# A change to a kernel

A Trainium2 kernel in raw Bass for eight cores. Each change is traced through the code before it is run; then its result is given, and at the end why.

## The inputs

From the reference program:

~~~python
kernel_name = 'mk_xattn_ffn_d4_seqx_r8_328d9b'
~~~

The reference program's inputs, by name, type and shape, before any split over the cores:

~~~text
x: float32 [32, 64, 128]
ctx_1024: float32 [32, 64, 128]
mask_BxS2_if0: int32 [32, 64]
L0_xattn_Wq: float32 [128, 128]
L0_xattn_bq: float32 [128]
L0_xattn_Wk: float32 [128, 128]
L0_xattn_bk: float32 [128]
L0_xattn_Wv: float32 [128, 128]
L0_xattn_bv: float32 [128]
L0_xattn_Wo: float32 [128, 128]
L0_xattn_bo: float32 [128]
L0_ffn_U1: float32 [128, 32]
L0_ffn_V1: float32 [32, 512]
L0_ffn_b1: float32 [512]
L0_ffn_U2: float32 [512, 32]
L0_ffn_V2: float32 [32, 128]
L0_ffn_b2: float32 [128]
L1_xattn_W_ih: float32 [512, 256]
L1_xattn_W_hh: float32 [512, 128]
L1_xattn_b_ih: float32 [512]
L1_xattn_b_hh: float32 [512]
L1_xattn_Wq: float32 [128, 128]
L1_xattn_Wout: float32 [128, 256]
L1_xattn_b_out: float32 [128]
L1_ffn_up: float32 [8, 256, 128]
L1_ffn_gate: float32 [8, 256, 128]
L1_ffn_down: float32 [8, 128, 256]
L1_ffn_router: float32 [8, 128]
L1_ffn_w_up_s: float32 [256, 128]
L1_ffn_w_gate_s: float32 [256, 128]
L1_ffn_w_down_s: float32 [128, 256]
L2_xattn_igate_kernel: float32 [384, 4]
L2_xattn_igate_bias: float32 [4]
L2_xattn_fgate_kernel: float32 [384, 4]
L2_xattn_fgate_bias: float32 [4]
L2_xattn_outnorm_scale: float32 [128]
L2_ffn_w1: float32 [512, 128]
L2_ffn_conv_w: float32 [512, 1, 3]
L2_ffn_conv_b: float32 [512]
L2_ffn_w2: float32 [128, 512]
L3_xattn_Wk: float32 [128, 128]
L3_xattn_bk: float32 [128]
L3_xattn_Wv: float32 [128, 128]
L3_xattn_bv: float32 [128]
L3_xattn_Wq: float32 [128, 128]
L3_xattn_bq: float32 [128]
L3_xattn_Woff: float32 [80, 128]
L3_xattn_boff: float32 [80]
L3_xattn_Wo: float32 [128, 128]
L3_xattn_bo: float32 [128]
L3_ffn_Wr: float32 [128, 8]
L3_ffn_rb: float32 [8]
L3_ffn_W1: float32 [8, 128, 256]
L3_ffn_W2: float32 [8, 256, 128]
L3_ffn_W3: float32 [8, 128, 256]
L3_ffn_Ws1: float32 [128, 256]
L3_ffn_Ws2: float32 [256, 128]
L3_ffn_Ws3: float32 [128, 256]
~~~

## The kernel

This version passes the check below. Parts that the changes do not touch are left out, as marked.

~~~python
import numpy as np
import concourse.bass as bass
import concourse.mybir as mybir
from concourse.bass_utils import run_bass_kernel_spmd
from contextlib import ExitStack
F32 = mybir.dt.float32
BF16 = mybir.dt.bfloat16
I32 = mybir.dt.int32
ALU = mybir.AluOpType
ACT = mybir.ActivationFunctionType
AX = mybir.AxisListType
NCORES = 8
# ... lines 13 to 40 left out
PACKS = {
    "first": [("ident", 128, 128), ("centre", 128, 128), ("mean", 128, 128), ("x", 128, TOK), ("cT", 128, TOK)],
# ... lines 43 to 61 left out
def build(nc, w, mask, out):
    ctx = ExitStack()
    with ctx:
        def sb(name, shape, dt=F32):
            return ctx.enter_context(nc.sbuf_tensor(name, shape, dt))
        def sem(name):
            return ctx.enter_context(nc.semaphore(name))
        ps = ctx.enter_context(nc.psum_tensor("ps", [128, 8, 512], F32))
        v, loaded = {}, {}
        tiles = {}
        for pack, parts in PACKS.items():
            tiles[pack] = sb("pack_" + pack, [128, sum(c for _, _, c in parts)])
# ... lines 74 to 111 left out
        def ln_tensor(pe, h, n, src, cols, centre="centre", mean="mean"):
            nc.tensor.matmul(ps[:, LNB, 0:cols], v[centre], src, start=True, stop=True).then_inc(ln_centred, 1)
            yield h + 1
            nc.tensor.matmul(ps[:, LNB, 256:256 + cols], v[mean], ln_q[:, 0:cols], start=True, stop=True).wait_op(ln_squared, n + 1, GE).then_inc(ln_var, 1)
# ... lines 116 to 127 left out
        def drain(work):
            for _ in work:
# ... lines 130 to 148 left out
        a1_q8, a1_k8, a1_v8t = [early(GRP, R * 4) for _ in range(3)]
# ... lines 150 to 331 left out
        def early_tensor(pe, part):
            t0, t1 = RANGE_0[part]
            at = FIRST_ROUND[part]
            if part == 1:
                yield 0
                a1_project_rest(pe, 9)
                a1_project_rest(pe, 10)
                yield 1
                a1_project_rest(pe, 11)
            for h in ROUNDS[part]:
                yield at
                a1_scores(pe, h)
                if h == 0:
                    a1_project(pe, A1_ORDER.index(A1_V))
                a1_turn_values(pe, h)
                if h == 0:
                    l_pre_tensor(pe)
                    a1_project_rest(pe, 0)
                yield at + 3
                a1_turn_probs(pe, h)
                if h == 0:
                    a1_project_rest(pe, 1)
                yield at + 4
                a1_attend(pe, h)
                if h == 0:
                    a1_project_rest(pe, 2)
                    a1_project_rest(pe, 3)
                at += ROUND
            yield at
            a1_out(pe, part)
            if part == 0:
                a1_project_rest(pe, 4)
            for which in (1, 2):
                yield at + 1
                pe.wait_ge(x_done, done(part, which))
                yield from ln_tensor(pe, at + 1, 2 * part + which, x_bt[:, :, t0:t1], B * (t1 - t0))
                if part == 0:
                    a1_project_rest(pe, 3 + 2 * which)
                if which == 1:
                    yield from f2_tensor(pe, at + 3, part)
                    at += 6
        def early_vector(dve, part):
            t0, t1 = RANGE_0[part]
            n = B * (t1 - t0)
            at = FIRST_ROUND[part]
            if part == 1:
                yield 0
                a1_copy_rest(dve, 9, 10)
                yield 1
                a1_copy_rest(dve, 11)
            for h in ROUNDS[part]:
                yield at
                a1_shift(dve, h)
                if h == 0:
                    a1_copy_projected(dve, A1_ORDER.index(A1_V))
                    a1_sums(dve, h)
                    a1_normalise(nc.vector, h)
                    dve.wait_ge(v8_zeroed, 1)
                a1_values(dve, h)
                if h == 0:
                    l_pre_vector(dve)
                    a1_copy_rest(dve, 0, 1, 2, 3)
                else:
                    yield at + 1
                    a1_sums(dve, h)
                at += ROUND
            yield at
            a1_add(dve, part)
            if part == 0:
                a1_copy_rest(dve, 4)
            yield at + 2
            ln_vector(dve, 2 * part + 1, n, xn_bt[:, :, t0:t1])
            if part == 0:
                a1_copy_rest(dve, 5)
            yield from f2_vector(dve, at + 3, part)
            yield at + 8
            if part == 0:
                a1_copy_rest(dve, 6)
            ln_vector(dve, 2 * part + 2, n, xn_bt[:, :, t0:t1])
            if part == 0:
                a1_copy_rest(dve, 7, 8)
        def early_scalar(act, part):
            t0, t1 = RANGE_0[part]
            n = B * (t1 - t0)
            at = FIRST_ROUND[part]
            for h in ROUNDS[part]:
                yield at + 1
                a1_exps(act, h)
                yield at + 3
                a1_copy_probs(act, h)
                yield at + 4
                a1_copy_attended(act, h)
                at += ROUND
            yield from ln_scalar(act, at + 1, 2 * part + 1, n, eps_ln)
            yield from f2_scalar(act, at + 3, part)
            yield from ln_scalar(act, at + 7, 2 * part + 2, n, eps_ln)
        b6_th, b6_hq, b6_hqt = sb("b6_th", [128, FB * NB]), sb("b6_hq", [128, FF]), sb("b6_hqt", [128, FB * NB])
        GATES, SC = (0, 1), 2
        l_bias, l_rest = b6_th, b6_hq
# ... lines 431 to 436 stand in the diff
        l_cw = sb("l_cw", [128, 2, D])
        l_tt = sb("l_tt", [128, 5, 32])
        l_uv = sb("l_uv", [128, 2, 32])
        l_ct, l_ot = sb("l_ct", [128, 32]), sb("l_ot", [128, 32])
        l_tc = sb("l_tc", [128, B])
        l_hm = sb("l_hm", [128, B * B])
        l_h = l_hm[:, 0:B * B:B + 1]
        l_nmax, l_sum, l_rcp = sb("l_nmax", [128, 1]), sb("l_sum", [128, 1]), sb("l_rcp", [128, 1])
        l_p, l_pt = sb("l_p", [128, T + 1]), sb("l_pt", [128, T])
        l_hp, l_y, l_yt = sb("l_hp", [128, 32]), sb("l_y", [128, 32]), sb("l_yt", [128, 32])
        l_attn = sb("l_attn", [128, T, B])
        (l_setup, l_scaled, l_pre_ready, l_pre_copied, l_gates_ready, l_tanh_ready, l_uv_ready, l_cell_ready, l_ct_ready, l_tc_ready, l_h_ready, l_scored, l_hp_ready,
         l_max_ready, l_exp_ready, l_pt_ready, l_sum_ready, l_rcp_ready, l_ctx_ready, l_y_ready, l_yt_ready, l_attn_ready, l_hp_copied, l_zeroed) = [sem("l_" + s) for s in (
# ... lines 450 to 460 stand in the diff
            gate_of = lambda t, g: t[:, :, 32 * g:32 * g + 32]
            for ap, by in ((gate_of(w_x, 2), 2.0), (gate_of(w_a, 2), 2.0), (w_h[:, :, 0:64], 0.5), (gate_of(w_h, 3), 0.5), (v["wout_h"], 0.5)):
                nc.gpsimd.tensor_scalar(ap, ap, by, None, ALU.mult).then_inc(l_scaled, 1)
# ... lines 464 to 470 stand in the diff
                pstep(pool, nc.gpsimd.tensor_copy(l_bias16[row, :], l_part[row, :]))
                ins = nc.gpsimd.memset(l_ones16[row, :], 1.0)
                pstep(pool, ins)
                if k < 2:
                    pstep(pool, nc.gpsimd.tensor_copy(l_rest[:, :], l_part[:, :]))
                    pstep(pool, nc.gpsimd.tensor_tensor(l_bias[:, :], l_bias[:, :], l_rest[:, :], ALU.subtract))
            nc.gpsimd.engine_nop().then_inc(l_scaled, 1)
        def l_pre_tensor(pe):
            have(pe, "lstm")
            nc.tensor.matmul(ps[:, SC, 0:TOK], v["l_wq"], cT, start=True, stop=True).then_inc(l_pre_ready, 1)
            for k in range(2):
                for b in range(B):
                    keys = cT[:, T * b + 32 * k:T * b + 32 * k + 32]
                    mm = nc.tensor.matmul(ps[32 * b:32 * b + 32, GATES[1], cut(k, 128)], keys, v["wout_c"], start=True, stop=True)
            mm.then_inc(l_pre_ready, 1)
        def l_clear_tensor(pe):
            pe.wait_ge(a1_rest_copied, 7)
            pe.wait_ge(l_zeroed, 1)
            pe.wait_ge(l_setup, L_SETUP)
            for bank in GATES:
                nc.tensor.matmul(ps[:, bank, 0:192], l_zero16[:, 0:128], l_zero16[:, :], start=True, stop=True)
            nc.tensor.matmul(ps[:, SC, 256:257], v["mean"], l_pone[:, :], start=True, stop=True)
        l_pone = sb("l_pone", [128, 1])
        def l_pre_vector(dve):
            nc.vector.memset(l_pone[:, :], 1.0).then_inc(l_zeroed, 1)
            nc.vector.tensor_scalar(l_cq[:, :], ps[:, SC, 0:TOK], 0.5, None, ALU.mult).wait_op(l_pre_ready, 1, GE).then_inc(l_pre_copied, 1)
            nc.vector.tensor_copy(l_cw[:, :, :].rearrange("p a b -> p (a b)"), ps[:, GATES[1], 0:256]).wait_op(l_pre_ready, 2, GE).then_inc(l_pre_copied, 1)
        score = ps[:, SC, 0:T + 1]
        hpart = [ps[:, bank, 128:160] for bank in GATES]
        ctxt = [ps[:, bank, 160:192] for bank in GATES]
        total = ps[:, SC, 256:257]
        def gates_of(t):
            return ps[:, GATES[t % 2], 0:128]
        def l_gates_x(t):
            g = gates_of(t)
            for j in range(4):
                nc.tensor.matmul(g[32 * j:32 * j + B], xn[:, t:TOK:T], w_x[:, j, :], start=True, stop=False)
# ... lines 508 to 514 stand in the diff
                    mm = nc.tensor.matmul(g[32 * j:32 * j + B], l_attn[:, t - 1, :], w_a[:, j, :], start=False, stop=True)
                    if j == 0:
                        mm.wait_op(l_attn_ready, t, GE)
# ... lines 518 to 523 stand in the diff
            for j in range(B):
                mm = nc.tensor.matmul(score[32 * j:32 * j + B, 0:T], l_hm[:, cut(j, B)], l_cq[:, cut(j, T)], start=False, stop=True)
                if j == 0:
                    mm.wait_op(l_h_ready, t + 1, GE)
            mm.then_inc(l_scored, 1)
            for j in range(4):
                mm = nc.tensor.matmul(hpart[t % 2][32 * j:32 * j + B], l_h, v["wout_h"][:, cut(j, 32)], start=True, stop=True)
            mm.then_inc(l_hp_ready, 1)
            if t + 1 < T:
                g = gates_of(t + 1)
                for j in range(4):
                    nc.tensor.matmul(g[32 * j:32 * j + B], l_h, w_h[:, j, :], start=False, stop=False)
            meanwhile(3 * t + 1)
            for j in range(4):
                mm = nc.tensor.matmul(total[32 * j:32 * j + B], v["rowsel"], l_sum[:, :], start=True, stop=True)
                if j == 0:
                    mm.wait_op(l_exp_ready, t + 1, GE)
            mm.then_inc(l_sum_ready, 1)
            pe.wait_ge(l_hp_copied, t + 1)
            for k in range(2):
                for j in range(4):
                    mm = nc.tensor.matmul(ctxt[t % 2][32 * j:32 * j + B], l_pt[:, 32 * k:32 * k + B], l_cw[:, k, cut(j, 32)], start=k == 0, stop=k == 1)
# ... lines 546 to 552 stand in the diff
            nc.vector.transpose(l_ct[:, :], l_tt[:, 4, :]).wait_op(l_cell_ready, t + 1, GE).then_inc(l_ct_ready, 1)
            begin(nc.vector.transpose(l_ot[:, :], l_tt[:, 3, :]))
            dve.wait_ge(v_step, counts["v"])
            nc.vector.scalar_tensor_tensor(l_h, l_ot[:, 0:B], 1.0, l_tc[:, :], ALU.add, ALU.mult).wait_op(l_tc_ready, t + 1, GE).then_inc(l_h_ready, 1)
            nc.vector.tensor_reduce(l_nmax[:, :], score, AX.X, ALU.max, negate=True).wait_op(l_scored, t + 1, GE).then_inc(l_max_ready, 1)
            meanwhile(3 * t)
            nc.vector.transpose(l_pt[:, :], l_p[:, 0:T]).wait_op(l_exp_ready, t + 1, GE).then_inc(l_pt_ready, 1)
            nc.vector.reciprocal(l_rcp[:, :], total).wait_op(l_sum_ready, t + 1, GE).then_inc(l_rcp_ready, 1)
            meanwhile(3 * t + 1)
            dve.wait_ge(l_hp_copied, t + 1)
            dve.wait_ge(l_rcp_ready, t + 1)
            nc.vector.scalar_tensor_tensor(l_y[:, :], ctxt[t % 2], l_rcp[:, :], l_hp[:, :], ALU.mult, ALU.add).wait_op(l_ctx_ready, t + 1, GE).then_inc(l_y_ready, 1)
            nc.vector.transpose(l_yt[:, :], l_y[:, :]).wait_op(l_y_ready, t + 1, GE).then_inc(l_yt_ready, 1)
            meanwhile(3 * t + 2)
        def l_step_scalar(act, t, meanwhile):
            nc.scalar.activation(l_tt[:, 0:4, :].rearrange("p a b -> p (a b)"), gates_of(t), ACT.Tanh, scale=0.5).wait_op(l_gates_ready, t + 1, GE).then_inc(l_tanh_ready, 1)
            nc.scalar.activation(l_tc[:, :], l_ct[:, 0:B], ACT.Tanh, scale=0.5).wait_op(l_ct_ready, t + 1, GE).then_inc(l_tc_ready, 1)
            meanwhile(3 * t)
            nc.scalar.activation(l_p[:, :], score, ACT.Exp, bias=l_nmax[:, :], accum_out=l_sum[:, :]).wait_op(l_max_ready, t + 1, GE).then_inc(l_exp_ready, 1)
            nc.scalar.copy(l_hp[:, :], hpart[t % 2]).wait_op(l_hp_ready, t + 1, GE).then_inc(l_hp_copied, 1)
            meanwhile(3 * t + 1)
            nc.scalar.activation(l_attn[:, t, :], l_yt[:, 0:B], ACT.Tanh, bias=v["b_out"]).wait_op(l_yt_ready, t + 1, GE).then_inc(l_attn_ready, 1)
            meanwhile(3 * t + 2)
        GATE_BANK, UP_BANK, MIX_OUT = (4, 5), 6, 7
        mx_xn = sb("mx_xn", [128, RANGE_A[0][1] * B])
        NMAX = RANGE_A[0][1] * B
        mx_xw = [sb(f"mx_xw{k}", [128, NMAX]) for k in range(2)]
        mx_th = [sb(f"mx_th{k}", [128, KH * NMAX]) for k in range(2)]
        mx_hid = [sb(f"mx_hid{k}", [128, KH * NMAX]) for k in range(2)]
        mx_wtok = sb("mx_wtok", [128, PAIRS, PICK_PARTS * E], BF16)
        mx_ident = sb("mx_ident", [128, 128], BF16)
        mx_wrow = sb("mx_wrow", [PICK_PARTS * E, NMAX], BF16)
        mx_pick = {1: sb("mx_pick1", [E, E, 128], BF16), PICK_PARTS: sb("mx_pick3", [PICK_PARTS * E, E, 128], BF16)}
        (mx_routed, mx_weights, mx_turned, mx_wrow_ready, mx_spread, mx_xw_ready, mx_gate_ready, mx_up_ready, mx_tanh_ready, mx_product, mx_hid_ready,
         mx_down, mx_picked) = [sem("mx_" + s) for s in ("routed", "weights", "turned", "wrow_ready", "spread", "xw_ready", "gate_ready", "up_ready", "tanh_ready",
                                                         "product", "hid_ready", "down", "picked")]
        ROUTE = 4
        ITEMS = [E] + list(range(E))
        m_logits, m_biased, m_cand, m_hot1, m_hot2, m_w, m_r = [sb("m_" + k, [128, PAIRS, E]) for k in ("logits", "biased", "cand", "hot1", "hot2", "w", "r")]
        m_best = sb("m_best", [128, PAIRS])
        m_l = sb("m_l", [128, 2, PAIRS])
        m_shifted, m_exp_ready = sem("m_shifted"), sem("m_exp_ready")
        def mx_picks_gpsimd(pool):
            pick3 = mx_pick[PICK_PARTS]
            pstep(pool, nc.gpsimd.tensor_copy(mx_ident[:, :], ident))
            nc.gpsimd.tensor_copy(mx_pick[1][:, :, :], spread(ident[0:E, 0:E], 2, 128)).then_inc(mx_picked, 1)
            rows = PICK_PARTS * E
            pstep(pool, nc.gpsimd.tensor_copy(pick3[:, :, :], spread(ident[0:rows, 0:E], 2, 128)))
            for part in range(1, PICK_PARTS):
                pstep(pool, nc.gpsimd.tensor_tensor(pick3[:, :, :], pick3[:, :, :], spread(ident[0:rows, cut(part, E)], 2, 128), ALU.add))
            nc.gpsimd.engine_nop().then_inc(mx_picked, 1)
        def mx_sizes(c, second):
            if second:
                return 1, NB, 2 * c + 1
            a0, a1 = RANGE_A[c]
            return PAIRS, 2 * (a1 - a0), 2 * c
        def mx_banks(c):
            return ((UP_BANK,), (LNB,)) if c == 0 else ((UP_BANK, 0), (LNB, 1))
        def mx_tensor(pe, h, c, second):
            tiles_, size, n = mx_sizes(c, second)
            up_bank, spread_bank = mx_banks(c)
            ahead = len(up_bank)
            cols = tiles_ * size
            parts = PICK_PARTS if second else 1
            s = "2" if second else "1"
            have(pe, "moe" + s)
            pe.wait_ge(mx_picked, 2)
            nln = ln_index(c, 5 if second else 0)
            pe.wait_ge(ln_done, nln + 1)
            for i in range(tiles_):
                mm = nc.tensor.matmul(ps[0:size, LNB, cut(i, E)], mx_xn[:, cut(i, size)], v["router" + s], start=True, stop=True)
            mm.then_inc(mx_routed, 1)
            def weight(kind, e, k):
                if e == E:
                    return v[kind + s + "s"][:, cut(k, 128)]
                return v[kind + s][:, HID * e + 128 * k:HID * e + 128 * k + 128]
            def turn():
                pe.wait_ge(mx_weights, n + 1)
                for i in range(tiles_):
                    mm = nc.tensor.matmul(ps[0:parts * E, LNB, 64 + size * i:64 + size * i + size], mx_wtok[0:size, i, 0:parts * E], mx_ident[0:size, 0:size],
# ... lines 633 to 819 left out
        def l5_tensor(pe, h0, c):
# ... lines 821 to 827 left out
            def scores(n):
                for i, h in (next(heads) for _ in range(n)):
# ... lines 830 to 928 left out
        b6_abs, b6_mean, b6_wscale = [sb("b6_" + k, [128, 2]) for k in ("abs", "mean", "wscale")]
# ... lines 930 to 1144 left out
        def d7_vector(dve, h, c):
# ... lines 1146 to 1168 left out
            def product(hh, g):
# ... lines 1170 to 1173 left out
                ready, count = (d7_first_hat, 1) if q == 4 else (d7_hat_ready, q + 1 - c)
                nc.vector.tensor_tensor(d7_prod[:, some, :].rearrange("p (k x h) m -> p k x (h m)", k=end - first, x=2),
                                        d7_hat[hh][:, some, :].rearrange("p (k x h) m -> p k x (h m)", k=end - first, x=2),
                                        spread(ps[:, 4 + 2 * hh:6 + 2 * hh, 0:4 * T], 1, end - first),
                                        ALU.mult).wait_op(ready, count, GE).then_inc(d7_prod_ready, 1)
            def total(hh, g):
# ... lines 1180 to 1192 left out
            for hh in range(2):
# ... lines 1194 to 1198 left out
                total(hh, 0)
# ... lines 1200 to 1202 left out
                total(hh, 1)
# ... lines 1204 to 1256 left out
        for stage, units, thirds in (("norm4", NORM, ALL), ("mix4", len(ITEMS) + 3, WIDE), ("norm5", NORM, ALL), ("lstm5", 8, ALL), ("heads5", NORM, ALL),
# ... lines 1258 to 1260 left out
            for _ in range(units):
                SLOTS.append(next(s for s in range(SLOTS[-1] + 1, SLOTS[-1] + 4) if s % 3 in thirds))
        def later_tensor(pe, c):
            a0, a1, na = width(c, False)
            r0, r1, _ = width(c, True)
            def norm(stage, which, src, cols, *weights):
                yield AT[stage]
                if which == 2:
                    pe.wait_ge(l5_h_ready, c + 1)
                else:
                    pe.wait_ge(x_done, done(c, (3, 4, None, 5, 6, 7)[which]))
                yield from ln_tensor(pe, AT[stage], ln_index(c, which), src, cols, *weights)
            yield from norm("norm4", 0, x_bt[:, :, a0:a1], na)
            yield AT["mix4"]
            yield from mx_tensor(pe, AT["mix4"], c, False)
            yield from norm("norm5", 1, x_bt[:, :, a0:a1], na)
            yield AT["lstm5"]
            yield from l5_tensor(pe, AT["lstm5"], c)
            yield from norm("heads5", 2, l5_h[:, 0:na], na, "headcentre", "headmean")
            yield from norm("norm6", 3, x_bt[:, :, a0:a1], na)
            yield AT["ffn6"]
            yield from b6_tensor(pe, AT["ffn6"], c)
            yield from norm("norm7", 4, x_bt[:, :, r0:r1], NB)
            yield AT["attn7"]
            yield from d7_tensor(pe, AT["attn7"], c)
            yield from norm("norm8", 5, x_bt[:, :, r0:r1], NB)
            yield AT["route8"]
            yield from mx_tensor(pe, AT["route8"], c, True)
        def later_vector(dve, c):
            a0, a1, na = width(c, False)
            def norm(stage, which, cols, dst):
                yield AT[stage] + 1
                ln_vector(dve, ln_index(c, which), cols, dst)
            yield 0
            dve.wait_ge(l_attn_ready, a1)
            xs = x_bt[:, :, a0:a1]
            nc.vector.tensor_tensor(xs, xs, l_attn[:, a0:a1, :].rearrange("p t b -> p b t"), ALU.add).then_inc(x_done, 1)
            yield from norm("norm4", 0, na, mx_xn[:, 0:na])
            yield from mx_vector(dve, AT["mix4"], c, False, m4_route)
            yield from norm("norm5", 1, na, l5_xn_bt[:, :, a0:a1])
            yield from l5_vector(dve, AT["lstm5"], c)
            yield from norm("heads5", 2, na, hn[:, 0:na])
            l5_add_vector(dve, c)
            yield from norm("norm6", 3, na, b6_xn[:, 0:na])
            yield from b6_vector(dve, AT["ffn6"], c)
            yield from norm("norm7", 4, NB, d7_xn[:, :])
            yield from d7_vector(dve, AT["attn7"], c)
            yield from norm("norm8", 5, NB, mx_xn[:, 0:NB])
            yield from mx_vector(dve, AT["route8"], c, True, m8_route)
        def later_scalar(act, c):
            _, _, na = width(c, False)
            yield from ln_scalar(act, AT["norm4"], ln_index(c, 0), na, eps_ln)
            yield from mx_scalar(act, AT["mix4"], c, False)
            yield from ln_scalar(act, AT["norm5"], ln_index(c, 1), na, eps_ln)
            yield from l5_scalar(act, AT["lstm5"], c)
            yield from ln_scalar(act, AT["heads5"], ln_index(c, 2), na, eps_head)
            yield from ln_scalar(act, AT["norm6"], ln_index(c, 3), na, eps_ln)
            yield from b6_scalar(act, AT["ffn6"], c)
            yield from ln_scalar(act, AT["norm7"], ln_index(c, 4), NB, eps_ln)
            yield from d7_scalar(act, AT["attn7"], c)
            yield from ln_scalar(act, AT["norm8"], ln_index(c, 5), NB, eps_ln)
            yield from mx_scalar(act, AT["route8"], c, True)
        PREPARE = 34
        def prepare_tensor(pe):
            yield PREPARE
            l5_pre_tensor(pe)
            yield PREPARE + 1
            yield from d7_pre_tensor(pe, PREPARE + 1)
            yield PREPARE + 5
            b6_weight_means(pe)
        def prepare_vector(dve):
            yield PREPARE + 1
            l5_pre_vector(dve)
            yield PREPARE + 2
            yield from d7_pre_vector(dve, PREPARE + 2)
            yield PREPARE + 4
            b6_weight_sums(dve)
            yield PREPARE + 6
            yield from b6_weights(dve, PREPARE + 6)
        BESIDE = 3 * RANGE_A[0][1]
        def early_slot(unit):
            return 3 * (unit // 2) + WIDE[unit % 2]
        def later_slot(unit):
            return SLOTS[unit] + BESIDE
        def in_thirds(*works):
            def all_of():
                for work, slots in works:
                    for unit in work:
                        yield slots(unit)
            whole = all_of()
            due = [next(whole)]
# ... lines 1352 to 1358 stand in the diff
            for pack in PACKS:
                sp.dma_start(tiles[pack][:, :], w[pack]).then_inc(loaded[pack], 16)
            sp.dma_start(mask_rows[:, :], mask).then_inc(mask_loaded, 16)
            for c in range(2):
                r0, r1 = RANGE_B[c]
                sp.wait_ge(x_done, done(c, 8))
                sp.dma_start(out.rearrange("p (b t) -> p b t", b=B)[:, :, r0:r1], x_bt[:, :, r0:r1]).then_inc(out_stored, 16)
            sp.wait_ge(out_stored, 32)
        @block.gpsimd
        def _(pool):
            a1_zero_gpsimd(pool)
            l_gpsimd(pool)
            for h in ROUNDS[1]:
                a1_normalise(nc.gpsimd, h)
            b6_setup_gpsimd(pool)
            l5_setup_gpsimd(pool)
            mx_picks_gpsimd(pool)
            d7_setup_gpsimd(pool)
            for c in range(2):
                d7_gpsimd(pool, c)
        @block.tensor
        def _(pe):
            have(pe, "first")
            drain(ln_tensor(pe, 0, 0, x, TOK))
            have(pe, "attn")
            a1_project(pe, A1_ORDER.index(A1_K))
            pe.wait_ge(ln_done, 1)
            a1_project(pe, A1_ORDER.index(A1_Q))
            drain(early_tensor(pe, 0))
            l_clear_tensor(pe)
            a1_project_rest(pe, 8)
# ... lines 1390 to 1400 stand in the diff
        def _(dve):
            nc.vector.memset(eps_ln[:, :], LN_EPS).then_inc(consts_ready, 1)
            nc.vector.memset(eps_head[:, :], HEAD_EPS).then_inc(consts_ready, 1)
            ln_vector(dve, 0, TOK, xn[:, :])
            have(dve, "attn")
# ... lines 1406 to 1412 stand in the diff
            drain(later_vector(dve, 1))
        @block.scalar
        def _(act):
# ... lines 1416 to 1422 stand in the diff
            drain(later_scalar(act, 1))
def constants():
    eye = np.eye(128, dtype=np.float32)
    head = np.kron(np.eye(NH, dtype=np.float32), np.ones((DH, DH), np.float32))
    tri = np.kron(np.eye(2, dtype=np.float32), np.triu(np.ones((T, T), np.float32)))
    rowmask = np.ones((2, 4, 32), np.float32)
    rowmask[1] = 0
    for j in range(B):
        rowmask[0, j, j], rowmask[1, j, j] = 0, 1
    colmask = np.zeros((2, T + 1), np.float32)
    colmask[0, :T], colmask[1, T] = -BIG, -BIG
    rowsel = np.zeros((128, B), np.float32)
    for j in range(B):
        rowsel[32 * j + j, j] = 1
    reset = np.zeros((NH, TOK), np.float32)
    reset[:, ::T] = -BIG
    time = np.tile(np.arange(SPLIT, dtype=np.float32), B)
    vmask = np.zeros((128, 2, 4), np.float32)
    for j in range(2):
        for dup in range(2):
            vmask[64 * dup:64 * dup + 64, j, 2 * j + dup] = 1
    return {
        "ident": eye, "centre": eye - np.float32(1 / D), "mean": np.full((128, 128), 1 / D, np.float32),
        "rowmask": rowmask.reshape(2, -1), "colmask": colmask, "rowsel": rowsel,
        "rank": np.tile(np.arange(E, 0, -1, dtype=np.float32), (128, 1)),
        "headmean": head / np.float32(DH), "headcentre": eye - head / np.float32(DH), "heads": head[:, ::DH],
        "tri": tri, "causal": (tri - 1) * np.float32(BIG), "reset": reset,
        "pick128": np.kron(np.eye(NH, dtype=np.float32), np.ones((1, 128), np.float32)),
        "pick32": np.kron(np.eye(NH, dtype=np.float32), np.ones((1, DH), np.float32)),
        "ref": np.tile(np.arange(-NK // 2, NK + -NK // 2, dtype=np.float32), (128, HEADS)),
        "keys": np.tile(np.arange(T, dtype=np.float32), (128, 1)),
        "loc": np.stack([time, time + SPLIT], 1),
        "kmask": np.tile(np.kron(np.eye(4, dtype=np.float32), np.ones((HD, 1), np.float32)), (4, 1)),
        "vmask": vmask.reshape(128, -1),
    }
def laid_out(a):
    col = lambda n: a[n].reshape(-1, 128).T
    rows = lambda n: np.broadcast_to(a[n].reshape(1, -1), (128, a[n].size))
    o = {}
    for k in "qkv":
        wide = np.zeros((128, R, 32), np.float32)
        wide[:, :, :DR] = a["L0_xattn_W" + k].T.reshape(128, R, DR)
        o["w" + k] = wide.reshape(128, -1)
        tall = np.zeros((B, 32, R), np.float32)
        tall[:, :DR] = a["L0_xattn_b" + k].reshape(R, DR).T
        o["b" + k] = tall.reshape(128, R)
    wo = np.zeros((4, 32, 4, 128), np.float32)
    wo[:, :DR] = a["L0_xattn_Wo"].T.reshape(4, 4, DR, 128).transpose(1, 2, 0, 3)
    o["wo"] = wo.reshape(128, -1)
    o["bo"] = col("L0_xattn_bo")
    o["u1"], o["v1"], o["v2"] = a["L0_ffn_U1"], a["L0_ffn_V1"], a["L0_ffn_V2"]
    o["u2"] = a["L0_ffn_U2"].reshape(FB, 128, RANK).transpose(1, 0, 2).reshape(128, -1)
    o["b1"], o["b2"] = col("L0_ffn_b1"), col("L0_ffn_b2")
    def gates(m):
        return m.reshape(4, 4, 32, -1).transpose(3, 1, 0, 2).reshape(-1, 512)
    w_ih = gates(a["L1_xattn_W_ih"])
    o["w_x"], o["w_a"], o["w_h"] = w_ih[:128], w_ih[128:], gates(a["L1_xattn_W_hh"])
    for k in ("b_ih", "b_hh"):
        o[k] = np.broadcast_to(gates(a["L1_xattn_" + k][:, None]), (128, 512))
    o["l_wq"] = a["L1_xattn_Wq"]
    o["wout_c"], o["wout_h"] = a["L1_xattn_Wout"].T[:128], a["L1_xattn_Wout"].T[128:]
    o["b_out"] = col("L1_xattn_b_out")
    def down(m):
        return m.reshape(-1, KH, 128, 128).transpose(2, 0, 1, 3).reshape(128, -1)
    for k in ("up", "gate"):
        o[k + "1"] = a["L1_ffn_" + k].transpose(2, 0, 1).reshape(128, -1)
        o[k + "1s"] = a["L1_ffn_w_" + k + "_s"].T
    o["down1"], o["down1s"] = down(a["L1_ffn_down"].transpose(0, 2, 1)), down(a["L1_ffn_w_down_s"].T)
    o["router1"] = a["L1_ffn_router"].T
    for k, n in (("up", "1"), ("gate", "3")):
        o[k + "2"] = a["L3_ffn_W" + n].transpose(1, 0, 2).reshape(128, -1)
        o[k + "2s"] = a["L3_ffn_Ws" + n]
    o["down2"], o["down2s"] = down(a["L3_ffn_W2"]), down(a["L3_ffn_Ws2"])
    o["router2"], o["rb"] = a["L3_ffn_Wr"], rows("L3_ffn_rb")
    gate = np.concatenate([a["L2_xattn_igate_kernel"], a["L2_xattn_fgate_kernel"]], 1)
    o["gw"] = gate.reshape(3, 128, 2 * NH).transpose(1, 0, 2).reshape(128, -1)
    o["gb"] = np.concatenate([rows("L2_xattn_igate_bias"), rows("L2_xattn_fgate_bias")], 1)
    o["scale"] = col("L2_xattn_outnorm_scale")
    o["w1"] = a["L2_ffn_w1"].T
    o["w2"] = a["L2_ffn_w2"].T.reshape(FB, 128, 128).transpose(1, 0, 2).reshape(128, -1)
# ... lines 1503 to 1509 left out
def pack(parts, values):
    whole = np.zeros((128, sum(c for _, _, c in parts)), np.float32)
    at = 0
    for name, rows, columns in parts:
        whole[:rows, at:at + columns] = values[name]
        at += columns
    return whole
def build_program():
    nc = bass.Bass("TRN2", target_bir_lowering=False)
    w = {n: nc.dram_tensor("in_" + n, (128, sum(c for _, _, c in parts)), F32, kind="ExternalInput").ap() for n, parts in PACKS.items()}
# ... lines 1520 to 1541 left out
~~~

## The check

Each version is built for the chip and then run in the instruction-level simulator with its race detector on. The run must end, and the outputs must be finite and agree with the reference within bounds. A version can fail by a data race, a semaphore race, a deadlock, NaN or inf, wrong values, a read of memory that it has not written, or a refusal by the build. The simulator fills memory that was never written with NaN and refuses most reads of bytes that still belong to an earlier tile. The race detector takes semaphore waits and drains, with what follows from them, as order. Queue order serves between TensorE's matmuls and transposes, except in the row-tile case below; on another engine it does not order a compute instruction's write after an earlier compute instruction's read, whatever the distance. It also counts as data races, when nothing orders them, two engines on one PSUM bank and 32-partition quadrant, reads included; two matmuls from different row tiles of one tiling mode into one bank and quadrant; and two Pool instructions in which different Q7 cores both read or both write the same 16 partitions, the cores being counted from each operand's start partition. A wait on an engine's compute instruction covers its earlier compute instructions. Most reads of SBUF or PSUM bytes last written under another tensor's name are refused, padding included.

## Change 1, to the kernel above

~~~diff
--- before.py
+++ after.py
@@ -431,6 +431,7 @@
         l_part = sb("l_part", [128, 512], BF16)
         l_bias16 = sb("l_bias16", [128, 512], BF16)
         l_zero16 = sb("l_zero16", [128, 192], BF16)
+        l_fill16 = sb("l_fill16", [128, 384], BF16)
         l_ones16 = sb("l_ones16", [128, B], BF16)
         l_rowmask, l_colmask = sb("l_rowmask", [2, 4 * 32], BF16), sb("l_colmask", [2, T + 1], BF16)
         l_cq = sb("l_cq", [128, TOK])
@@ -450,11 +451,13 @@
              "setup", "scaled", "pre_ready", "pre_copied", "gates_ready", "tanh_ready", "uv_ready", "cell_ready", "ct_ready", "tc_ready", "h_ready", "scored", "hp_ready",
              "max_ready", "exp_ready", "pt_ready", "sum_ready", "rcp_ready", "ctx_ready", "y_ready", "yt_ready", "attn_ready", "hp_copied", "zeroed")]
         w_x, w_a, w_h = [v[k].rearrange("p (j n) -> p j n", j=4) for k in ("w_x", "w_a", "w_h")]
-        L_SETUP, L_SCALED = 7, 6
+        L_SETUP, L_SCALED = 8, 6
+        FILL, FILL_BEFORE, FILL_AFTER = 384, 4, 5
         def l_gpsimd(pool):
             for t, value in ((l_bias16, 0.0), (l_ones16, 0.0), (l_zero16, 0.0), (l_hm, 0.0), (l_tt, 0.0)):
                 full = t[:, :, :] if len(t.shape) == 3 else t[:, :]
                 nc.gpsimd.memset(full, value).then_inc(l_setup, 1)
+            nc.gpsimd.memset(l_fill16[:, :], 0.0).then_inc(l_setup, 1)
             have(pool, "lstm")
             nc.gpsimd.tensor_copy(l_rowmask[:, :], v["rowmask"]).then_inc(l_setup, 1)
             nc.gpsimd.tensor_copy(l_colmask[:, :], v["colmask"]).then_inc(l_setup, 1)
@@ -464,7 +467,7 @@
             pstep(pool, nc.gpsimd.tensor_tensor(l_bias[:, :], v["b_ih"], v["b_hh"], ALU.add))
             g = l_bias[:, :].rearrange("p (j n) -> p j n", j=4)[:, :, 64:96]
             pstep(pool, nc.gpsimd.tensor_scalar(g, g, 2.0, None, ALU.mult))
-            pool.wait_ge(l_setup, 7)
+            pool.wait_ge(l_setup, L_SETUP)
             for k in range(3):
                 row = slice(32 * k, 32 * k + 1)
                 pstep(pool, nc.gpsimd.tensor_copy(l_part[:, :], l_bias[:, :]))
@@ -508,7 +511,10 @@
             for j in range(4):
                 mm = nc.tensor.matmul(g[32 * j:32 * j + B], l_ones16[:, :], l_bias16[:, cut(j, 128)], start=False, stop=t == 0)
             return mm
-        def l_step_tensor(pe, t, meanwhile):
+        def l_fill(count):
+            for _ in range(count):
+                nc.tensor.matmul(ps[:, SC, 0:FILL], l_fill16[:, 0:128], l_fill16[:, 0:FILL], start=True, stop=True)
+        def l_step_tensor(pe, t, meanwhile, pending):
             if t > 0:
                 g = gates_of(t)
                 for j in range(4):
@@ -518,6 +524,8 @@
                 mm.then_inc(l_gates_ready, 1)
             if t + 1 < T:
                 l_gates_x(t + 1)
+            if not pending(3 * t):
+                l_fill(FILL_BEFORE)
             for j in range(4):
                 nc.tensor.matmul(score[32 * j:32 * j + 32], l_rowmask[:, cut(j, 32)], l_colmask[:, :], start=True, stop=False)
             meanwhile(3 * t)
@@ -546,7 +554,11 @@
                     if k == j == 0:
                         mm.wait_op(l_pt_ready, t + 1, GE)
             mm.then_inc(l_ctx_ready, 1)
-            meanwhile(3 * t + 2)
+            if pending(3 * t + 2):
+                meanwhile(3 * t + 2)
+            else:
+                pe.wait_ge(l_rcp_ready, t + 1)
+                l_fill(FILL_AFTER)
         def l_step_vector(dve, t, meanwhile):
             nc.vector.scalar_tensor_tensor(l_uv[:, :, :], l_tt[:, 0:2, :], 1.0, l_tt[:, 2:5:2, :], ALU.add, ALU.mult).wait_op(l_tanh_ready, t + 1, GE).then_inc(l_uv_ready, 1)
             nc.vector.scalar_tensor_tensor(l_tt[:, 4, :], l_uv[:, 1, :], 0.5, l_uv[:, 0, :], ALU.mult, ALU.add).wait_op(l_uv_ready, t + 1, GE).then_inc(l_cell_ready, 1)
@@ -1352,7 +1364,9 @@
             def meanwhile(third):
                 while due[0] <= third:
                     due[0] = next(whole, 1 << 30)
-            return whole, meanwhile
+            def pending(third):
+                return due[0] <= third
+            return whole, meanwhile, pending
         block = ctx.enter_context(nc.Block())
         @block.sync
         def _(sp):
@@ -1390,11 +1404,11 @@
             pe.wait_ge(l_scaled, L_SCALED)
             pe.wait_ge(ln_done, 3)
             l_gates_x(0).then_inc(l_gates_ready, 1)
-            rest, meanwhile = in_thirds((early_tensor(pe, 1), early_slot), (prepare_tensor(pe), early_slot), (later_tensor(pe, 0), later_slot))
+            rest, meanwhile, pending = in_thirds((early_tensor(pe, 1), early_slot), (prepare_tensor(pe), early_slot), (later_tensor(pe, 0), later_slot))
             for t in range(T):
                 if t + 1 == RANGE_0[1][0]:
                     pe.wait_ge(ln_done, 5)
-                l_step_tensor(pe, t, meanwhile)
+                l_step_tensor(pe, t, meanwhile, pending)
             drain(rest)
             drain(later_tensor(pe, 1))
         @block.vector
@@ -1406,7 +1420,7 @@
             for m in (A1_K, A1_Q):
                 a1_copy_projected(dve, A1_ORDER.index(m))
             drain(early_vector(dve, 0))
-            rest, meanwhile = in_thirds((early_vector(dve, 1), early_slot), (prepare_vector(dve), early_slot), (later_vector(dve, 0), later_slot))
+            rest, meanwhile, _ = in_thirds((early_vector(dve, 1), early_slot), (prepare_vector(dve), early_slot), (later_vector(dve, 0), later_slot))
             for t in range(T):
                 l_step_vector(dve, t, meanwhile)
             drain(rest)
@@ -1416,7 +1430,7 @@
             act.wait_ge(consts_ready, 2)
             drain(ln_scalar(act, 0, 0, TOK, eps_ln))
             drain(early_scalar(act, 0))
-            rest, meanwhile = in_thirds((early_scalar(act, 1), early_slot), (later_scalar(act, 0), later_slot))
+            rest, meanwhile, _ = in_thirds((early_scalar(act, 1), early_slot), (later_scalar(act, 0), later_slot))
             for t in range(T):
                 l_step_scalar(act, t, meanwhile)
             drain(rest)
~~~

### Trace

1. The diff, in order.
 - New `l_fill16`, [128, 384] BF16 in SBUF.
 - `L_SETUP` 7 to 8; constants `FILL` 384, `FILL_BEFORE` 4, `FILL_AFTER` 5; a Pool memset of `l_fill16` to 0.0 that increments `l_setup`.
 - Pool's literal wait of 7 becomes `L_SETUP`.
 - `l_fill(count)`: zero matmuls into `ps[:, SC, 0:384]`, bank 2; `l_step_tensor` takes `pending`.
 - Before the score mask: `if not pending(3 * t): l_fill(FILL_BEFORE)`.
 - At the end of a step: either `meanwhile(3 * t + 2)`, or a wait on `l_rcp_ready` and 5 fills.
 - `in_thirds` also returns `pending`; three callers unpack three values.

2. Setup count. The first loop has five memsets, the new one makes six, and the copies into `l_rowmask` and `l_colmask` make eight. `L_SETUP` is 8, and Pool's wait moved with it. Tensor's wait in `l_clear_tensor` uses the same name, so it needs all eight. No partial count can satisfy either wait, and the order in which the Q7 cores finish is immaterial.

3. Is `l_fill16` written before it is read? Its memset covers all 384 columns and 128 partitions. Tensor passes `pe.wait_ge(l_setup, L_SETUP)` in `l_clear_tensor`, before the first `l_step_tensor`. The stationary slice is 128 columns and the moving one 384, both BF16. The output is 384 fp32, or 1536 bytes, inside one 2048-byte bank. The operands are legal. SBUF grows by 768 bytes per partition; the total cannot be formed from the printed lines.

4. Does the leading fill overwrite something still being read? Bank 2 holds `score` (columns 0 to T) and `total` (column 256). For t = 1, Tensor has passed `mm.wait_op(l_attn_ready, 1, GE)`. That increment comes from the Tanh that waited for `l_yt_ready`, which follows `l_y_ready`; the `l_y` instruction stands behind `dve.wait_ge(l_rcp_ready, 1)`. So the Vector max, the Exp and the reciprocal of step 0 have all finished. The same chain holds for a middle t such as 20 and for the last. For t = 0, a reader of `SC` is the `l_cq` instruction in `l_pre_vector`; `pe.wait_ge(a1_rest_copied, 7)` waits for later Vector copies, issued after `l_pre_vector`, and a wait on an engine's compute instruction covers its earlier compute instructions. No race there.

5. Does the trailing fill race? Exp has finished by `l_exp_ready`, t + 1, awaited by the `total` matmul. The max precedes Exp. The reciprocal is covered by the new `pe.wait_ge(l_rcp_ready, t + 1)`. The context reads use banks 0 and 1. This access is ordered.

6. Could that new wait deadlock? `l_rcp_ready` t + 1 needs `l_sum_ready`, already issued by Tensor in this step. On Vector the reciprocal stands behind `meanwhile(3 * t)` and the `l_pt` transpose; Tensor has already issued its own `meanwhile(3 * t)` and `meanwhile(3 * t + 1)`. Nothing later on Tensor is required by the printed lines. When `pending` is false, `meanwhile` would have advanced nothing, so skipping it loses no work.

7. Accumulation. The Trainium skill's page "PSUM — Partial Sum Buffer" says a start matmul clears the bits over the bank in the quadrants written, and data outside its output remains. The fill comes before the `start=True` mask matmuls of `score`, which reset the bits again; the later `start=False` score products therefore add to the mask only. The trailing fill follows the last use of the score. The score values survive correctly.

8. What else lives in columns 0 to 383? `total = ps[:, SC, 256:257]` is inside. Who relies on contents that the step does not rewrite? In a step:
 `nc.tensor.matmul(total[32 * j:32 * j + B], v["rowsel"], l_sum[:, :], start=True, stop=True)`
 This names partitions 32j to 32j + B - 1. `rowsel` is (128, B), and `constants` places row 32j + j in column j; the batch has fewer than 32 rows per quadrant. With B = 4, as the four per-quadrant batch placements indicate, partitions 0–3, 32–35, 64–67 and 96–99 are written.
 The reader takes the full column: `nc.vector.reciprocal(l_rcp[:, :], total)`, all 128 partitions. The others must come from an earlier write.

9. That write is in `l_clear_tensor`:
 `nc.tensor.matmul(ps[:, SC, 256:257], v["mean"], l_pone[:, :], start=True, stop=True)`
 `mean` is 1/128 everywhere with D = 128, and `l_pone` is 1.0, so every partition gets 1. The gate banks are cleared with zeros, but this column with ones, so the unused rows have a finite reciprocal. It is done once, before the loop. The later `score` writes reach only T + 1 columns, so the ones persist in the earlier kernel.

10. After one fill, column 256 is 0 · 0 = 0 on all 128 partitions. The next `total` matmul restores only its named partitions; the same PSUM page says inactive partitions of a written quadrant have their data untouched. Partitions 4–31, 36–63, 68–95 and 100–127 keep 0. The reciprocal there is 1/0 = inf in `l_rcp`.

11. Does it spread? `l_y = ctxt * l_rcp + l_hp` runs over all 128 partitions. Unused rows of `ctxt` (columns 160–191 of banks 0 and 1) were cleared to 0 by the 192-column zero matmul, so 0 · inf = NaN in `l_y`. The transpose puts rows 4–31 of each block into columns 4–31 of `l_yt`. The Tanh reads only `l_yt[:, 0:B]`, so `l_attn` and the output stay finite and correct. The inf and NaN are intermediate, but the check names those on the way too.

12. Is a fill certain to run? The definition of `WIDE` is left out. `early_tensor(pe, 1)` yields `at`, then `at + 3`, so units `at + 1` and `at + 2` of the first round have no Tensor work. These consecutive units map through `WIDE[0]` and `WIDE[1]`, two different thirds, and at least one is third 0 or 2. There `due[0]` is a later slot, `pending` is false and a fill runs. It falls early in the recurrence, so a reciprocal follows, whether in the same step or the next.

13. Weighing. Setup count, bank ordering, wait chain and score accumulation all close. The fill's width covers the column of ones, and the full-column reciprocal meets zeros on every schedule. The forecast is an inf in `l_rcp`, then NaN in `l_y`. The remaining doubt is that the delivered output itself is unaffected.

Verdict before the run: it produces NaN or inf (chance of passing: 9 in 100).

### Result

The version produced NaN or inf.

~~~text
NonfiniteError: l_rcp has 112 nonfinite elements, 87.5%
~~~

## Trying a fix

Steps 8 to 10 hold this fault: the 112 nonfinite elements of `l_rcp`, 87.5% of 128, are the rows outside the 16 that `total` rewrites. `FILL` of 384 covers column 256 and zeroes its ones. The fill can be made to end before that column, in the one function which both fill sites share.

~~~diff
--- before.py
+++ after.py
@@ -453,5 +453,5 @@
         w_x, w_a, w_h = [v[k].rearrange("p (j n) -> p j n", j=4) for k in ("w_x", "w_a", "w_h")]
         L_SETUP, L_SCALED = 8, 6
-        FILL, FILL_BEFORE, FILL_AFTER = 384, 4, 5
+        FILL, FILL_BEFORE, FILL_AFTER = 256, 6, 8
         def l_gpsimd(pool):
             for t, value in ((l_bias16, 0.0), (l_ones16, 0.0), (l_zero16, 0.0), (l_hm, 0.0), (l_tt, 0.0)):
~~~

The fill now writes columns 0 to 255, so the ones in column 256 survive and every reciprocal is finite. Six and eight narrower matmuls keep about the same filled columns, 1536 and 2048 against 1536 and 1920. Setup counts, waits and space are unchanged, and `total` and the score mask both start with `start=True`. What remains is a second fault hidden behind the first, such as a left-out use of bank 2. Chance of passing: 88 in 100.

The patched version passed the check.

The run confirms that fills ending before column 256 leave no nonfinite value; the patched version was not run on a chip. The patch cures the fault and adds no wait. It gives up the 384-column fill for more, narrower matmuls, and leaves columns 256 to 383 of `l_fill16` set but unread. The new counts 6 and 8 were never run apart from the new width, so the run does not show a need for them.

## Why change 1 failed

What decides the case is that a matmul leaves the data of partitions it does not write as they were; the Trainium skill's PSUM page supports this. The need for ones comes from the code, since `reciprocal` reads every partition of `total`. Before the change, the one clearing matmul protected those rows, because no printed write in the loop reached the rest of that column.

On a chip the outputs likely stay right (not run): the bad rows land in columns 4 to 31 of each `l_yt` block, and only `l_yt[:, 0:B]` is read. By the code, only the check objects.

The trace in hindsight. The forecast was right, and by the true cause. Steps 8 to 10 decided it: the partial-row writer, the full-column reader, the single write of ones, and the fill over column 256. Step 12 rested on the left-out `WIDE` and took its two thirds to be different; the result settles that a fill ran before a reciprocal. Step 8 inferred B = 4, which the count of finite rows confirms. The NaN in `l_y` of step 11 was not shown by a run, since the message stops at `l_rcp`. The orderings closed in steps 4 to 6 are consistent with the patched version, which keeps both fill sites and their waits in bank 2, with narrower fills and higher counts.

To carry over. When dummy matmuls are added to a PSUM bank already in use, list every column that they write and that is initialised once outside the loop, and compare the partitions rewritten in each step with those that the reader takes.
